# A change to a kernel

A Trainium2 kernel in raw Bass. Each change is traced through the code before it is run; then its result is given, and at the end why.

## The inputs

From the reference program:

~~~python
kernel_name = 'mk_seq_postln_d1_jaxref_r4_80aa3b'
~~~

The reference program's inputs, by name, type and shape:

~~~text
L0_attn_x: float32 [8, 512, 256]
L0_attn_ln1_w: float32 [256]
L0_attn_ln1_b: float32 [256]
L0_attn_Wqk: float32 [64, 256]
L0_attn_bqk: float32 [64]
L0_attn_Wv: float32 [512, 256]
L0_attn_bv: float32 [512]
L0_attn_Wg: float32 [512, 256]
L0_attn_bg: float32 [512]
L0_attn_Wo: float32 [256, 512]
L0_attn_bo: float32 [256]
L0_attn_ln2_w: float32 [256]
L0_attn_ln2_b: float32 [256]
L0_attn_gamma: float32 [4, 64]
L0_attn_beta: float32 [4, 64]
L0_attn_pos_emb: float32 [65]
L0_ffn_Wfc_s: float32 [256, 1024]
L0_ffn_bfc_s: float32 [1024]
L0_ffn_Wproj_s: float32 [1024, 256]
L0_ffn_bproj_s: float32 [256]
L0_ffn_Wr: float32 [256, 8]
L0_ffn_Wfc: float32 [8, 256, 1024]
L0_ffn_bfc: float32 [8, 1024]
L0_ffn_Wproj: float32 [8, 1024, 256]
L0_ffn_bproj: float32 [8, 256]
~~~

## The kernel

This version passes the check below. Parts that the changes do not touch are left out, as marked.

~~~python
from contextlib import ExitStack
import numpy as np
import concourse.bass as bass
from concourse import mybir
F32 = mybir.dt.float32
F32R = mybir.dt.float32r
BF16 = mybir.dt.bfloat16
I32 = mybir.dt.int32
U32 = mybir.dt.uint32
ALU = mybir.AluOpType
ACT = mybir.ActivationFunctionType
AX = mybir.AxisListType.X
P = 128
B, T, D = 8, 512, 256
N = B * T
QK = 64
E = 512
G = 64
MAX_REL = 32
HID = 1024
NE = 8
KD = D // P
KE = E // P
KH = HID // P
TT = T // P
NT = N // P
S = 512
ST = S // P
# ... lines 29 to 35 stand in the diff
ROUTED = BIG + SMALL
assert ROUTED % 2 == 0
SLOTS = UNITS * HS
# ... lines 39 to 44 left out
def is_int(n):
    return isinstance(n, int)
# ... lines 47 to 52 left out
def need(engine, sem, n):
    if not is_int(n) or n > 0:
        engine.wait_ge(sem, n)
class Links:
    def __init__(self, engine, sem):
        self.engine, self.sem, self.base, self.k, self.loop = engine, sem, 0, 0, None
# ... lines 59 to 64 left out
    def at(self, base):
        self.base, self.k = base, 0
# ... lines 67 to 91 left out
def build(nc, a, out):
    ctx = ExitStack()
    def sem(name):
        return ctx.enter_context(nc.semaphore(name))
    XHL = nc.dram_tensor("x1_parts", (B, P, 2 * KD * T), F32, kind="Internal").ap()
    X1D = nc.dram_tensor("x1_rows", (N, D), F32, kind="Internal").ap()
    XS = nc.dram_tensor("slot_rows", (SLOTS, ROW), F32, kind="Internal").ap()
    YY = nc.dram_tensor("expert_results", (2 * N, D), F32, kind="Internal").ap()
    with ctx:
        keep = lambda n, s, t: ctx.enter_context(nc.sbuf_tensor("k_" + n, s, t))
        ident = keep("ident", [P, P], F32)
        ones2 = keep("ones2", [2, P], F32R)
# ... lines 104 to 106 left out
        SHW = 1 - FIRST % 2
        wfc1 = [keep(f"wfc1{p}", [P, KD, HID], F32R) for p in "hl"]
        wpj1 = [keep(f"wpj1{p}", [P, KH, D], F32R) for p in "hl"]
        bfc = [keep(f"bfc{i}", [P, KH], F32) for i in range(2)]
# ... lines 111 to 117 stand in the diff
        experts(nc, a, out, locals())
# ... lines 119 to 125 stand in the diff
        sb = lambda n, s, t=F32: ctx.enter_context(nc.sbuf_tensor("s_" + n, s, t))
        sem = lambda n: ctx.enter_context(nc.semaphore(n))
        pair = lambda n, s: [sb(n + p, s, F32R) for p in "hl"]
# ... lines 129 to 131 left out
        bias = sb("bias", [P, G])
        ln2 = sb("ln2", [P, 2, D])
        wr = sb("wr", [P, KD, NE])
        wqk, wv, wg, wo = (pair(n, s) for n, s in (("wqk", [P, 2, KD, P]), ("wv", [P, KD, E]),
# ... lines 136 to 144 left out
        xT = sb("xT", [P, KD, T])
        v = sb("v", [P, TT, E])
        qk = sb("qk", [P, 2, T])
        qkr = sb("qkr", [P, 2, T])
        heads = sb("heads", [P, 2, T])
        kT = sb("kT", [P, TT, P])
        att = sb("att", [P, TT, P])
# ... lines 152 to 158 stand in the diff
        x1T = sb("x1T", [P, KD, T])
        x1h, x1l = pair("x1", [P, KD, T])
# ... lines 161 to 163 left out
        half = sb("half", [P, 2 * TT], I32)
        raw = wstage[:, :, :].rearrange("p a n -> p (a n)")
# ... lines 166 to 171 stand in the diff
        ld_w = [sem(f"{n}_loaded") for n in ("wv", "wqk", "wg", "wo")]
        ld_x, ld_r = sem("x_loaded"), sem("residual_loaded")
        ld_s = sem("shared_weights_loaded")
        filled = sem("slots_emptied")
        wh_rd, wl_rd, split_s = sem("weights_hi_ready"), sem("weights_lo_ready"), sem("shared_weights_split")
# ... lines 177 to 179 left out
        o_mm, o_ev, g_mm, g_ev = (sem(n) for n in ("o_product", "o_evacuated", "gate_product", "gate_ready"))
# ... lines 181 to 186 left out
        x1h_rd, x1l_rd, sh_st, x1_st = (sem(n) for n in ("x1h_ready", "x1l_ready", "parts_stored", "x1_stored"))
        tab_rd, z_scaled = sem("tables_ready"), sem("z_scaled")
        block = ctx.enter_context(nc.Block())
        x_view = a["x"].rearrange("(b t p) d -> b p t d", b=B, p=P)
        x1_view = X1D.rearrange("(b t p) d -> b p t d", b=B, p=P)
        EMPTYINGS = B - 2
        EMPTY_ROWS = SLOTS // P // EMPTYINGS
# ... lines 194 to 209 left out
        def _(sp):
            sp.dma_start(x_in[:, :, :], bidx(x_view, 0)).then_inc(ld_x, 16)
            def load(done, *pairs):
                for dst, src in pairs:
                    sp.dma_start(dst, src).then_inc(done, 16)
# ... lines 215 to 223 left out
            load(ld_c, (ln2[:, :, :], a["ln2"]), (wr[:, :, :], a["wr"]), (empty[:, :], a["empty"]),
                 (bfc[SHW][:, :], a["bfc"][NE]), (bpj_raw[SHW][:, :], a["bproj"][NE]))
            skew = a["ext"][G - 1:G - 1 + (2 * G - 2) * G].rearrange("(j n) -> j n", n=2 * G - 2)[:, 0:G]
            for h in range(2):
                sp.dma_start(bias[h * G:(h + 1) * G, :], skew).then_inc(ld_c, 16)
            def step(b):
                main, ahead, o, last = stages(b)
                if o:
                    need(sp, res_used, b - 1)
                    sp.dma_start(x_res[:, :, :], bidx(x_view, b - 1)).then_inc(ld_r, 16)
                c = b - 2
                if last:
                    sp.wait_ge(x1_rd, c + 1)
                    sp.dma_start(bidx(x1_view, c), x1[:, :, :]).then_inc(x1_st, 16)
# ... lines 238 to 244 left out
                if last:
                    dst = XHL[bass.ds(c, 1)].rearrange("b p n -> (b p) n")
                    sp.wait_ge(x1h_rd, 2 * c + 2)
                    sp.dma_start(dst[:, 0:KD * T], x1h[:, :, :].bitcast(F32).rearrange("p k n -> p (k n)")).then_inc(sh_st, 16)
                    sp.wait_ge(x1l_rd, 2 * c + 2)
                    sp.dma_start(dst[:, KD * T:], x1l[:, :, :].bitcast(F32).rearrange("p k n -> p (k n)")).then_inc(sh_st, 16)
                if is_int(b) and b == 0:
                    sp.wait_ge(ld_c, 16 * CONSTS)
                if not is_int(b) or b < EMPTYINGS:
                    dst = XS.rearrange("(q p r) w -> q p r w", p=P, r=EMPTY_ROWS)[bass.ds(b, 1)].rearrange("q p r w -> (q p) r w")
                    sp.dma_start(dst, empty[:, :].rearrange("p (o w) -> p o w", o=1).to_broadcast([P, EMPTY_ROWS, ROW])).then_inc(filled, 16)
                if is_int(b) and b == 0:
# ... lines 257 to 267 stand in the diff
        @block.gpsimd
        def _(pool):
            nc.gpsimd.memset(lgT[:, :], 0.0)
            nc.gpsimd.memset(att[:, :, :], 0.0).then_inc(tab_rd, 1)
            pool.wait_ge(ld_s, 16)
            for c in range(2):
                w = (wfc1, wpj1)[c]
                src = wstage[:, c, :].rearrange("p (k n) -> p k n", k=w[0].shape[1])
                nc.gpsimd.tensor_scalar(w[0][:, :, :], src, 1.0, 0.0, ALU.mult, ALU.add).then_inc(split_s, 1)
                pool.wait_ge(split_s, 2 * c + 1)
                nc.gpsimd.tensor_tensor(w[1][:, :, :], src, w[0][:, :, :].bitcast(F32), ALU.subtract).then_inc(split_s, 1)
# ... lines 279 to 293 left out
            pool.wait_ge(split_s, 4)
        @block.scalar
        def _(act):
            copy = lambda o, i: nc.scalar.activation(o, i, ACT.Copy)
            def weights_hi(n):
                act.wait_ge(ld_w[n], 16)
                copy(weights[n][0][:], raws[n]).then_inc(wh_rd, 1)
            def x_transposed(b):
                for c in range(KD):
                    act.wait_ge(xT_mm, 2 * b + c + 1)
                    nc.scalar.activation(xT[:, c, :], bank[(7, 0)[c]][:, :], ACT.Identity, scale=vec[:, L1W + c:L1W + c + 1],
                                         bias=vec[:, L1B + c:L1B + c + 1]).then_inc(xT_ev, 1)
# ... lines 306 to 313 stand in the diff
                    act.wait_ge(kT_mm, b + 1)
                    copy(kT[:, :, :].rearrange("p t (o n) -> p t o n", o=2),
                         bank[4][:, :].rearrange("p (t o n) -> p t o n", t=TT, o=2)[:, :, 1:2, :].to_broadcast([P, TT, 2, QK])).then_inc(kT_ev, 1)
                if main:
# ... lines 318 to 323 stand in the diff
                if main:
                    for s in range(2):
                        act.wait_ge(q_mm, 2 * b + s + 1)
                        need(act, qkr_rd, 2 * (b - 1) + s + 1)
                        nc.scalar.activation(qk[:, s, :], bank[4 + s][:, :], ACT.Silu,
                                             bias=vec[:, BQK + s:BQK + s + 1]).then_inc(q_ev, 1)
                    if is_int(b) and b == 0:
                        for m in range(KE):
                            act.wait_ge(g_mm, 4 * b + m + 1)
                            nc.scalar.activation(u[:, m, :], bank[m][:, :], ACT.Silu,
                                                 bias=vec[:, BG + m:BG + m + 1]).then_inc(g_ev, 1)
                        keys()
                    else:
                        keys()
                        for m in range(KE):
                            act.wait_ge(g_mm, 4 * b + m + 1)
                            nc.scalar.activation(u[:, m, :], bank[m][:, :], ACT.Silu,
                                                 bias=vec[:, BG + m:BG + m + 1]).then_inc(g_ev, 1)
                    act.wait_ge(kv_mm, b + 1)
                    nc.scalar.activation(kvh[:, :], bank[6][:, :], ACT.Copy, scale=1.0 / T).then_inc(kv_ev, 1)
# ... lines 344 to 349 stand in the diff
                        need(act, x1l_rd, 2 * (c - 1) + k + 1)
                        copy(x1T[:, k, :], bank[4 + k][:, :]).then_inc(x1T_ev, 1)
                    need(act, sh_st, 32 * c)
                    for k in range(KD):
                        act.wait_ge(x1T_ev, 2 * c + k + 1)
                        copy(x1h[:, k, :], x1T[:, k, :]).then_inc(x1h_rd, 1)
                if main:
# ... lines 357 to 365 stand in the diff
            for n in (1, 2, 3):
                weights_hi(n)
            steps(act, step, end=B + 3)
        @block.vector
        def _(dve):
            link = Links(dve, dve_own)
            tt = nc.vector.tensor_tensor
# ... lines 373 to 389 left out
            def xT_rest(b):
                for c in range(KD):
                    dve.wait_ge(xTh_rd, 2 * b + c + 1)
                    tt(xTl[:, c, :], xT[:, c, :], xTh[:, c, :].bitcast(F32), ALU.subtract).then_inc(xTl_rd, 1)
            def two_rows(dst, src, n, before=0):
                need(dve, tab_rd, before)
                link(nc.vector.tensor_copy(row_h[:, 0:n], src))
# ... lines 397 to 404 stand in the diff
                        dve.wait_ge(o_ev, 4 * B)
                        link(tt(z[:, :, :], z[:, :, :], ln2[:, 0:1, :].to_broadcast([P, TT, D]), ALU.mult))
                        dve.wait_ge(res_rd, B)
                        tt(z[:, :, :], z[:, :, :], x_res[:, :, :], ALU.add).then_inc(res_used, 1)
                    dve.wait_ge(res_used, c + 1)
                    stats([z[:, t, :] for t in range(TT)], TT)
# ... lines 411 to 423 stand in the diff
                        last_i = tt(qkr[:, s, :], qk[:, s, :], rope[:, s, :], ALU.mult)
                        last_i.then_inc(qkr_rd, 1)
# ... lines 426 to 431 left out
                if o:
                    yo = [bank[6 + t // 2][:, t % 2 * D:t % 2 * D + D] for t in range(TT)]
                    stats(yo, TT, lambda t: t % 2 or dve.wait_ge(o_mm, 2 * (b - 1) + t // 2 + 1))
# ... lines 435 to 459 left out
                def x1_rest():
                    for k in range(KD):
                        dve.wait_ge(x1h_rd, 2 * c + k + 1)
                        tt(x1l[:, k, :], x1T[:, k, :], x1h[:, k, :].bitcast(F32), ALU.subtract).then_inc(x1l_rd, 1)
                def rest(m):
                    dve.wait_ge(uh_rd, 4 * b + m + 1)
                    tt(ul[:, m, :], u[:, m, :], uh[:, m, :].bitcast(F32), ALU.subtract).then_inc(ul_rd, 1)
                if main:
                    for m in range(KE):
                        dve.wait_ge(u_mm, 4 * b + m + 1)
                        tt(u[:, m, :], u[:, m, :], bank[1 + m][:, :], ALU.mult).then_inc(u_ml, 1)
                        if m:
                            rest(m - 1)
                        elif last:
# ... lines 474 to 480 stand in the diff
            x_normed(0)
            def weights_lo(n):
                dve.wait_ge(wh_rd, n + 1)
                tt(weights[n][1][:], raws[n], weights[n][0][:].bitcast(F32), ALU.subtract).then_inc(wl_rd, 1)
# ... lines 485 to 513 left out
        def _(pe):
            mm, tr = nc.tensor.matmul, nc.tensor.transpose
            def three(o, wh, wl, xh, xl, start, stop):
                mm(o, wh, xl, start=start, stop=False)
                mm(o, wl, xh, start=False, stop=False)
                return mm(o, wh, xh, start=False, stop=stop)
            def transposes(src, banks, done):
                for c in range(KD):
# ... lines 522 to 531 stand in the diff
                    pe.wait_ge(xTh_rd, 2 * b + 2)
                    pe.wait_ge(xTl_rd, 2 * b + 2)
                    for t in range(TT):
                        if t:
                            need(pe, u_ml, 4 * (b - 1) + t)
                        cols = slice(t * P, (t + 1) * P)
                        mm(bank[t][:, :], ones2[:, :], bv2[:, :], start=True, stop=False)
                        for k in range(KD):
                            last_i = three(bank[t][:, :], xTh[:, k, cols], xTl[:, k, cols], wv[0][:, k, :], wv[1][:, k, :],
                                           False, k == KD - 1)
                        last_i.then_inc(v_mm, 1)
                if not is_int(b) or b >= 3:
                    pe.wait_ge(lt_ev, b - 2)
                    for t in range(TT):
                        last_i = tr(bank[7][:, t * P:(t + 1) * P], lgT[:, t * P:(t + 1) * P], ident[:, :])
# ... lines 547 to 584 left out
                def gate():
                    if at(0):
                        pe.wait_ge(wl_rd, 3)
                    for m in range(KE):
                        pe.wait_ge(v_ev, 4 * b + m + 1)
                        rows = slice(m * P, (m + 1) * P)
                        for k in range(KD):
                            last_i = three(bank[m][:, :], wg[0][:, k, rows], wg[1][:, k, rows], xTh[:, k, :], xTl[:, k, :],
                                           k == 0, k == KD - 1)
                        last_i.then_inc(g_mm, 1)
                if main:
# ... lines 596 to 599 left out
                    for t in range(TT):
                        last_i = mm(bank[6][:, :], kT[:, t, :], v[:, t, :], start=t == 0, stop=t == TT - 1)
                    last_i.then_inc(kv_mm, 1)
                if ahead:
                    pe.wait_ge(xn_ready, b + 2)
                    need(pe, o_ev, 4 * b)
                    pe.wait_ge(g_ev, 4 * b + 1)
# ... lines 607 to 612 stand in the diff
                        pe.wait_ge(x1T_ev, 2 * c)
                    transposes(x1, (4, 5), x1T_mm)
                if main:
                    pe.wait_ge(kvl_rd, b + 1)
                    pe.wait_ge(lq_rd, 16 * b + 16)
                    for m in range(KE):
# ... lines 619 to 622 left out
                        rows = slice(m * P, (m + 1) * P)
                        out = bank[1 + m]
                        mm(out[:, :], kvh[:, rows], lq[:, :], start=True, stop=False)
                        mm(out[:, :], kvl[QK:P, rows], lq[QK:P, :], start=False, stop=False)
                        for t in range(TT):
# ... lines 628 to 633 stand in the diff
                    pe.wait_ge(x1l_rd, 2 * c + 2)
                    if ahead:
                        pe.wait_ge(xT_ev, 2 * (b + 1) + 1)
                    if at(B):
                        pe.wait_ge(o_ev, 4 * B)
                    if at(B + 1):
                        pe.wait_ge(lg_ev, c)
# ... lines 641 to 646 stand in the diff
            pe.wait_ge(tab_rd, 2)
            steps(pe, step, end=B + 3)
STEP_LINKS = 33
SMALL_LINKS = 3
BLOCK_LINKS = 11
# ... lines 652 to 658 stand in the diff
        sem = lambda n: ctx.enter_context(nc.semaphore(n))
        SHW = shared["SHW"]
        wfc = [[sb(f"wfc0{p}", [P, KD, HID], F32R) for p in "hl"]]
        wpj = [[sb(f"wpj0{p}", [P, KH, D], F32R) for p in "hl"]]
        wfc.insert(SHW, wfc1)
# ... lines 664 to 670 stand in the diff
        hh = [sb(f"hh{i}", [P, S], F32R) for i in range(RING)]
        hl = [sb(f"hl{i}", [P, S], F32R) for i in range(RING)]
        y = sb("y", [P, ST, D])
        dest = [sb(f"dest{i}", [P, ST], I32) for i in range(2)]
# ... lines 675 to 689 left out
        trib = sb("trib", [P, 2, P], BF16)
        st = sb("mst", [P, 2 * TT, 6])
# ... lines 692 to 706 stand in the diff
        meta_rd = sem("slots_meta_ready")
        acc_rd = sem("acc_ready")
# ... lines 709 to 715 left out
        x1_view = X1D.rearrange("(t p) d -> p t d", p=P)
# ... lines 717 to 737 left out
        AFTER = [(-1, 1), (-1, 3), (-1, 4), (-1, 6), (-1, 7), (0, 1), (0, 3), (0, 4), (0, 5), (0, 6)]
        SUMS = {(LATE[-1] + n, j): piece for (n, j), piece in zip(AFTER, PIECES)}
# ... lines 740 to 746 stand in the diff
            blocks_fn(FIRST + 1, side(1), WITH_T, 0, r=1, r_next=2)
            for first, rounds, small in ((2, (BIG - 3) // 2, False), (BIG + 1, (SMALL - 3) // 2, True)):
# ... lines 749 to 757 left out
        def _(sp):
            def parts(n, i):
# ... lines 760 to 769 stand in the diff
                parts(n, n % 2)
            sp.wait_ge(own_rd, 1)
            def expert(r, i, small=False):
                e = sp.value_load(owner[0:1, bass.ds(r, 1)], min_val=0, max_val=NE - 1)
                w = a["wall"][bass.ds(e, 1)].rearrange("e p a n -> (e p) a n")
                for c in range(2):
                    need(sp, w_rd[c], r * 4)
                    sp.dma_start(wstage[:, c, :], w[:, c, :]).then_inc(ld_w[c], 16)
                    if c == 0:
# ... lines 779 to 784 left out
                        src = xs_view[0][bass.ds(r, 1)] if nt == ST else xs_view[1][bass.ds(r - BIG, 1)]
# ... lines 786 to 808 left out
            for b in range(B):
                for k in (1, 0):
                    if b >= PAIRS:
                        sp.wait_ge(*((o_rd, (b - PAIRS + 1) * TT) if k == 0 else (yy_rd, b - PAIRS + 1)))
                    src = yy_view[k].rearrange("p (b t) d -> b p t d", t=TT)[b]
                    sp.dma_start(pairs[b % PAIRS][:, k * TT * D:(k + 1) * TT * D].rearrange("p (t d) -> p t d", t=TT),
                                 src).then_inc(ld_y[b % PAIRS], 16)
            sp.wait_ge(last_rd, TT)
            sp.dma_start(out_view[B - 1], acc[:, (B - 1) * TT:, :]).then_inc(o_out, 16)
            sp.wait_ge(o_out, 16 * B)
        @block.gpsimd
        def _(pool):
# ... lines 821 to 826 stand in the diff
                nc.gpsimd.tensor_scalar(rows[:, :, D], cst[:, TOK:TOK + NT], 1.0, float(k * N), ALU.mult, ALU.add)
                nc.gpsimd.tensor_scalar(rows[:, :, D + 1], cnt[:, 4 + k, :], 1.0, 0.0, ALU.mult, ALU.add).then_inc(rows_rd, 1)
                pool.wait_ge(rows_rd, k + 1)
                for t in range(NT):
                    pool.indirect_dma_start(XS, bass.IndirectOffsetOnAxis(pos[k][:, t:t + 1].bitcast(U32), 0),
                                            rows[:, t, :], None).then_inc(sent[k], 16)
# ... lines 833 to 909 left out
        def _(dve):
# ... lines 911 to 923 left out
            def choose(k):
                link(red(cnt[:, 2 + k, :], over_experts(rt[0][:, :, :]), AX, ALU.max))
                link(tt(rt[2][:, :, :], rt[0][:, :, :], per_expert(cnt[:, 2 + k, :]), ALU.is_equal))
                link(tt(rt[2][:, :, :], rt[2][:, :, :], per_token(cst[:, KEY:KEY + NE]), ALU.mult))
                link(red(cnt[:, 6, :], over_experts(rt[2][:, :, :]), AX, ALU.max))
                link(tt(choice[k][:, :, :], rt[2][:, :, :], per_expert(cnt[:, 6, :]), ALU.is_equal))
                if k == 0:
                    link(stt(rt[0][:, :, :], choice[0][:, :, :], -2.0, rt[0][:, :, :], ALU.mult, ALU.add))
            def gates():
                tt(both[:, :], choice[0][:, :, :].rearrange("p e t -> p (e t)"), choice[1][:, :, :].rearrange("p e t -> p (e t)"),
                   ALU.add).then_inc(both_rd, 1)
                link(tt(cnt[:, 7, :], cnt[:, 2, :], cnt[:, 3, :], ALU.add))
                link(nc.vector.reciprocal(cnt[:, 7, :], cnt[:, 7, :]))
                for k in range(2):
                    last = tt(cnt[:, 4 + k, :], cnt[:, 2 + k, :], cnt[:, 7, :], ALU.mult)
# ... lines 939 to 945 stand in the diff
                link(nc.vector.tensor_tensor_scan(rt[2][:, :, :].rearrange("p e t -> p (e t)"), cst[:, GO_ON:GO_ON + NE * NT],
                                                  rt[1][:, :, :].rearrange("p e t -> p (e t)"), 0.0, ALU.mult, ALU.add))
# ... lines 948 to 992 left out
            def split_piece(r, i, piece, small):
# ... lines 994 to 1004 left out
                tt(w[1], src, w[0].bitcast(F32), ALU.subtract).then_inc(w_rd[c], 1)
            def slots_meta(r, i, small):
# ... lines 1007 to 1013 left out
                link(nc.vector.tensor_copy(row_h[:, 0:D], bpj_raw[i][:, :]))
                link(tt(row_t[:, 0:D], bpj_raw[i][:, :], row_h[:, 0:D].bitcast(F32), ALU.subtract))
                link(ts(row_t[:, 0:D], row_t[:, 0:D], mask2[:, 1:2], None, ALU.mult))
                stt(bpj[i][:, :], row_h[:, 0:D].bitcast(F32), mask2[:, 0:1], row_t[:, 0:D], ALU.mult, ALU.add).then_inc(bpj_rd, 1)
# ... lines 1018 to 1025 stand in the diff
                    dve.wait_ge(ld_acc, 16)
                for t in range(ST):
                    tok = bass.ds((n - ROUTED if late(n) else n) * ST + t, 1)
                    x1 = acc[:, tok, :] if late(n) else rows[:, tok, 0:D]
                    tt(acc[:, tok, :].rearrange("p o d -> p (o d)"), yb[i][t // 2][:, t % 2 * D:t % 2 * D + D],
                       x1.rearrange("p o d -> p (o d)"), ALU.add).then_inc(acc_rd, 1)
            def total(piece, batch_rows):
                for b in batch_rows:
                    sums = pairs[b % PAIRS]
                    if piece == "sum":
                        dve.wait_ge(yy_rd, b + 1)
                        if b >= FIRST:
                            dve.wait_ge(acc_rd, b * TT + TT)
# ... lines 1039 to 1049 left out
                if piece == "rstd":
# ... lines 1051 to 1055 left out
                    stt(mean[:, now], m_now[:, at], -1.0, r_now[:, at], ALU.mult, ALU.mult).then_inc(st_rd, 1)
            def tokens(n, i, plan, bank0, r=None, r_next=None, small=False):
                for k, (kind, j) in enumerate(plan):
                    cols = slice(0, P * (ST if r is None else size(r, small)))
                    if kind == "T":
                        cols = slice(0, size(r_next, small) * P)
                        dve.wait_ge(xh_rd, r_next * 2 + j + 1)
                        tt(xl[1 - i][:, j, cols], fcb[(bank0 + k) % 4][:, cols], xh[1 - i][:, j, cols].bitcast(F32), ALU.subtract).then_inc(xl_rd, 1)
                        continue
                    dve.wait_ge(hh_rd, n * KH + j + 1)
                    tt(hl[j % RING][:, cols], h[j % 2][:, cols], hh[j % RING][:, cols].bitcast(F32), ALU.subtract).then_inc(hl_rd, 1)
                    if is_int(n) and (n, j) in beside:
# ... lines 1068 to 1073 stand in the diff
                        total(*SUMS[n, j])
                    if r_next is not None:
                        split_piece(r_next, 1 - i, j, small)
                if r_next is not None:
                    slots_meta(r_next, 1 - i, small)
            def counted(n, *args, **kw):
# ... lines 1080 to 1083 left out
                else:
                    kw.setdefault("small", False)
                    first = 2 if kw.get("r") is None else FIRST + (BIG + 1 if kw["small"] else 2)
# ... lines 1087 to 1107 left out
        def _(pe):
            mm = nc.tensor.matmul
            def project(n, i, j, r, small):
                w = buffer(n, i, r)
                pe.wait_ge(hl_rd, n * KH + j + 1)
                if j == 0:
# ... lines 1114 to 1117 left out
                    if late(n) and n < LATE[0] + 2:
                        pe.wait_ge(y_ev, tiles(n - FIRST - 1, False))
                    elif late(n):
                        pe.wait_ge(acc_rd, (n - 1 - ROUTED) * ST)
                    elif r is None or (is_int(r) and r < 2):
# ... lines 1123 to 1129 stand in the diff
                    cols = slice(t * P, (t + 1) * P)
                    if j == 0:
                        mm(o, ones2[:, :], bpj[w][:, :], start=t % 2 == 0, stop=False, skip_group_check=True)
                    hs = (hh[j % RING], hl[j % RING], hh[j % RING])
                    for p, ws in enumerate((1, 0, 0)):
                        last = mm(o, hs[p][:, cols], wpj[w][ws][:, j, :], start=False,
                                  stop=j == KH - 1 and p == 2, skip_group_check=True)
# ... lines 1137 to 1143 stand in the diff
                        okind, oj = plan[k - 4]
                        if okind == "fc":
# ... lines 1146 to 1152 stand in the diff
                        else:
                            pe.wait_ge(xl_rd, r * 2 + oj + 1)
                    b = fcb[(bank0 + k) % 4]
# ... lines 1156 to 1162 left out
                    if j == 0:
                        if r is None:
                            pe.wait_ge(ld_xT[i], ((n - ROUTED if late(n) else n) - i) * 16 + 32)
# ... lines 1166 to 1171 left out
                    cols = slice(0, P * (ST if r is None else size(r, small)))
                    for c in range(KD):
                        for p, (ws, xs) in enumerate(((0, xl), (1, xh), (0, xh))):
# ... lines 1175 to 1189 stand in the diff
                            project(n - 1, 1 - i, KH - 2 + j, None, small)
                        else:
                            project(n - 1, 1 - i, KH - 2 + j, None if is_int(r) and r == 0 else r - 1, small)
# ... lines 1193 to 1220 left out
def layout(i):
    f = {k: np.asarray(v) for k, v in i.items()}
    A, F = "L0_attn_", "L0_ffn_"
    halves = lambda x: np.concatenate([x[..., QK // 2:], x[..., :QK // 2]], -1)
    twice = lambda x, y: np.stack([np.concatenate([x, y]), np.concatenate([halves(x), halves(y)])], 1)
    chunks = lambda x: x.reshape(-1, P, x.shape[-1]).transpose(1, 0, 2)
# ... lines 1227 to 1231 left out
    rows = np.zeros((2, 2, E), np.float32)
# ... lines 1233 to 1239 left out
    bfc = np.concatenate([f[F + "bfc"], f[F + "bfc_s"][None]]).reshape(NE + 1, KH, P).transpose(0, 2, 1)
# ... lines 1241 to 1255 left out
~~~

## The check

Each version is built for the chip and then run in the instruction-level simulator with its race detector on. The run must end, and the outputs must be finite and agree with the reference within bounds. A version can fail by a data race, a semaphore race, a deadlock, NaN or inf, wrong values, a read of memory that it has not written, or a refusal by the build. The simulator fills memory that was never written with NaN and refuses most reads of bytes that still belong to an earlier tile.

## Change 1, to the kernel above

~~~diff
--- before.py
+++ after.py
@@ -29,7 +29,7 @@
 HS = S // 2
 HT = HS // P
 SHARED = N // S
-FIRST = SHARED - 3
+FIRST = SHARED - 2
 UNITS = (2 * N - NE) // HS + NE
 BIG = (UNITS - NE) // 2
 SMALL = UNITS - 2 * BIG
@@ -111,7 +111,9 @@
         bpj_raw = [keep(f"bpj_raw{i}", [2, D], F32) for i in range(2)]
         bpj = [keep(f"bpj{i}", [2, D], F32R) for i in range(2)]
         xTh, xTl = [keep(f"xT{p}", [P, KD, T], F32R) for p in "hl"]
+        uh = keep("uh", [P, KE, T], F32R)
         ld_xT = [sem(f"parts_loaded{i}") for i in range(2)]
+        fc_mm, h_ev, hh_rd, hl_rd, pj_mm = (sem(n) for n in ("fc_product", "h_ready", "hh_ready", "hl_ready", "proj_product"))
         row_t = keep("row_t", [2, E], F32)
         row_h = keep("row_h", [2, E], F32R)
         attention(nc, a, locals())
@@ -119,7 +121,8 @@
 def attention(nc, a, shared):
     ident, ones2, mask2, logits = (shared[k] for k in ("ident", "ones2", "mask2", "logits"))
     wstage, wfc1, wpj1, bpj_raw, bpj = (shared[k] for k in ("wstage", "wfc1", "wpj1", "bpj_raw", "bpj"))
-    row_t, row_h, xTh, xTl, ld_xT = (shared[k] for k in ("row_t", "row_h", "xTh", "xTl", "ld_xT"))
+    row_t, row_h, xTh, xTl, uh, ld_xT = (shared[k] for k in ("row_t", "row_h", "xTh", "xTl", "uh", "ld_xT"))
+    fc_mm, h_ev, hh_rd, hl_rd, pj_mm = (shared[k] for k in ("fc_mm", "h_ev", "hh_rd", "hl_rd", "pj_mm"))
     bfc, SHW = shared["bfc"], shared["SHW"]
     XHL, X1D, XS = shared["XHL"], shared["X1D"], shared["XS"]
     with ExitStack() as ctx:
@@ -152,7 +155,7 @@
         kvh, kvl = pair("kv", [P, E])
         lq = sb("lq", [P, T], F32R)
         u = sb("u", [P, KE, T])
-        uh, ul = pair("u", [P, KE, T])
+        ul = sb("ul", [P, KE, T], F32R)
         z = sb("z", [P, TT, D])
         lgT = sb("lgT", [P, T])
         x1 = sb("x1", [P, TT, D])
@@ -166,6 +169,8 @@
         raw_v, raw_g = raw[:, 0:1024].rearrange("p (k n) -> p k n", k=KD), raw[:, 1024:2048].rearrange("p (k n) -> p k n", k=KD)
         raw_qk = raw[:, 2048:2560].rearrange("p (s k n) -> p s k n", s=2, k=KD)
         raw_o = raw[:, 2560:3584].rearrange("p (k n) -> p k n", k=KE)
+        e_h = [xT[:, k, :] for k in range(KD)]
+        e_hh, e_hl = ([w[i][:, k, :] for i in range(2) for k in range(KD)] for w in (wg, wv))
         raw_bv, raw_bo = raw[0:2, 3584:3584 + E], shared["bpj_raw"][1 - SHW]
         bank = [ctx.enter_context(nc.psum_tensor(f"bank{i}", [P, 512], F32)) for i in range(8)]
         ld_v0, ld_c0, ld_c1, ld_c = sem("norm_consts_loaded"), sem("bias_rows_loaded"), sem("rope_loaded"), sem("consts_loaded")
@@ -257,11 +262,11 @@
                     sp.wait_ge(wl_rd, 4)
                     sp.dma_start(wstage[:, :, :], a["wall"][NE]).then_inc(ld_s, 16)
             steps(sp, step, B - 2)
-            sp.wait_ge(g_mm, 4 * B)
-            sp.wait_ge(sh_st, 32)
-            src = XHL[0].rearrange("p (q n) -> p q n", q=2)
-            for q, dst in enumerate((xTh, xTl)):
-                sp.dma_start(dst[:, :, :].bitcast(F32).rearrange("p k n -> p (k n)"), src[:, q, :]).then_inc(ld_xT[0], 16)
+            for n, (done, dst) in enumerate((((g_mm, 4 * B), (xTh[:, :, :], xTl[:, :, :])), ((o_mm, 2 * B), (uh[:, 0:KD, :], uh[:, KD:, :])))):
+                sp.wait_ge(*done)
+                sp.wait_ge(sh_st, 32 * (n + 1))
+                for q in range(2):
+                    sp.dma_start(dst[q].bitcast(F32), XHL[n].rearrange("p (q k n) -> q p k n", q=2, k=KD)[q]).then_inc(ld_xT[n], 16)
             sp.wait_ge(x1_st, 16 * B)
             sp.wait_ge(sh_st, 32 * B)
             sp.wait_ge(filled, 16 * EMPTYINGS)
@@ -306,8 +311,19 @@
                 for c in range(KD):
                     act.wait_ge(xT_ev, 2 * b + c + 1)
                     copy(xTh[:, c, :], xT[:, c, :]).then_inc(xTh_rd, 1)
+            def expert_chunk(j):
+                act.wait_ge(fc_mm, j + 1)
+                need(act, hl_rd, j - 1)
+                nc.scalar.activation(e_h[j % 2], bank[j % 2][:, :], ACT.Gelu_apprx_tanh, bias=bfc[SHW][:, j:j + 1]).then_inc(h_ev, 1)
+                act.wait_ge(h_ev, j + 1)
+                need(act, pj_mm, j - 3)
+                copy(e_hh[j % 4], e_h[j % 2]).then_inc(hh_rd, 1)
+            def beside(*chunks):
+                for j in chunks:
+                    expert_chunk(j)
             def step(b):
                 main, ahead, o, last = stages(b)
+                at = lambda n: is_int(b) and b == n
                 def keys():
                     act.wait_ge(heads_rd, 2 * b + 2)
                     copy(lq[QK:P, :], heads[QK:P, 0, :]).then_inc(lqh_rd, 1)
@@ -318,6 +334,8 @@
                     for t in range(TT):
                         act.wait_ge(v_mm, 4 * b + t + 1)
                         nc.scalar.activation(v[:, t, :], bank[t][:, :], ACT.Silu).then_inc(v_ev, 1)
+                if at(B + 2):
+                    beside(7)
                 if not is_int(b) or b >= 3:
                     act.wait_ge(lg_mm, b - 2)
                     copy(logits[:, bass.ds((b - 3) * TT, TT), :], bank[7][:, :].rearrange("p (t n) -> p t n", t=TT)[:, :, 0:NE]).then_inc(lg_ev, 1)
@@ -344,6 +362,8 @@
                 if ahead:
                     x_transposed(b + 1)
                 c = b - 2
+                if at(B):
+                    beside(0, 1)
                 if last:
                     for k in range(KD):
                         act.wait_ge(x1T_mm, 2 * c + k + 1)
@@ -357,9 +377,15 @@
                     for m in range(KE):
                         act.wait_ge(u_ml, 4 * b + m + 1)
                         copy(uh[:, m, :], u[:, m, :]).then_inc(uh_rd, 1)
+                if at(B):
+                    beside(2)
+                if at(B + 1):
+                    beside(6)
                 if last:
                     act.wait_ge(lt_mm, c + 1)
                     copy(lgT[0:NE, :], bank[7][0:NE, :]).then_inc(lt_ev, 1)
+                if at(B):
+                    beside(3, 4, 5)
             weights_hi(0)
             act.wait_ge(ld_v0, 32)
             x_transposed(0)
@@ -397,8 +423,13 @@
                 link(tt(row_t[:, 0:n], src, row_h[:, 0:n].bitcast(F32), ALU.subtract))
                 link(nc.vector.tensor_scalar(row_t[:, 0:n], row_t[:, 0:n], mask2[:, 1:2], None, ALU.mult))
                 stt(dst, row_h[:, 0:n].bitcast(F32), mask2[:, 0:1], row_t[:, 0:n], ALU.mult, ALU.add).then_inc(tab_rd, 1)
+            def beside(*chunks):
+                for j in chunks:
+                    dve.wait_ge(hh_rd, j + 1)
+                    tt(e_hl[j % 4], e_h[j % 2], e_hh[j % 4].bitcast(F32), ALU.subtract).then_inc(hl_rd, 1)
             def step(b):
                 main, ahead, o, last = stages(b)
+                at = lambda n: is_int(b) and b == n
                 c = b - 2
                 if last:
                     if is_int(c) and c == B - 1:
@@ -411,13 +442,19 @@
                 if ahead:
                     dve.wait_ge(ld_x, 16 * (b + 2))
                     stats([x_in[:, t, :] for t in range(TT)], 0)
+                if at(B + 1):
+                    beside(3)
                 if ahead or last:
                     rstd(0 if ahead else TT, 2 * TT if last else TT)
+                if at(B + 1):
+                    beside(4)
                 if last:
                     need(dve, x1_st, 16 * c)
                     for t in range(TT):
                         last_i = norm(x1[:, t, :], z[:, t, :], TT + t)
                     last_i.then_inc(x1_rd, 1)
+                if at(B + 1):
+                    beside(5)
                 if main:
                     for s in range(2):
                         dve.wait_ge(q_ev, 2 * b + s + 1)
@@ -474,7 +511,10 @@
                             x1_rest()
                     rest(KE - 1)
                 elif last:
+                    if at(B):
+                        beside(0, 1)
                     x1_rest()
+                    beside(*((2,) if at(B) else (6, 7)))
             dve.wait_ge(ld_x, 16)
             stats([x_in[:, t, :] for t in range(TT)], 0)
             rstd(0, TT)
@@ -522,10 +562,39 @@
                     for t in range(TT):
                         last = tr(bank[banks[c]][:, t * P:(t + 1) * P], src[:, t, c * P:(c + 1) * P], ident[:, :])
                     last.then_inc(done, 1)
+            def fc(j):
+                if j == 0:
+                    pe.wait_ge(ld_xT[0], 32)
+                    pe.wait_ge(split_s, 4)
+                    pe.wait_ge(tab_rd, 5)
+                need(pe, h_ev, j - 1)
+                rows = slice(j * P, (j + 1) * P)
+                for k in range(KD):
+                    last_i = three(bank[j % 2][:, :], wfc1[0][:, k, rows], wfc1[1][:, k, rows], xTh[:, k, :], xTl[:, k, :],
+                                   k == 0, k == KD - 1)
+                last_i.then_inc(fc_mm, 1)
+            def proj(j):
+                pe.wait_ge(hl_rd, j + 1)
+                for t in range(TT):
+                    out = bank[2 + t // 2][:, t % 2 * D:t % 2 * D + D]
+                    cols = slice(t * P, (t + 1) * P)
+                    if j == 0:
+                        mm(out, ones2[:, :], bpj[SHW][:, :], start=t % 2 == 0, stop=False, skip_group_check=True)
+                    for p, (hs, w) in enumerate(((e_hh, 1), (e_hl, 0), (e_hh, 0))):
+                        last_i = mm(out, hs[j % 4][:, cols], wpj1[w][:, j, :], start=False, stop=j == KH - 1 and p == 2,
+                                    skip_group_check=True)
+                last_i.then_inc(pj_mm, 1)
+            def beside(*chunks):
+                for j in chunks:
+                    fc(j)
+                    if j >= 2:
+                        proj(j - 2)
             def step(b):
                 main, ahead, o, last = stages(b)
                 c = b - 2
                 at = lambda n: is_int(b) and b == n
+                if at(B + 2):
+                    fc(KH - 1)
                 if main:
                     if at(0):
                         pe.wait_ge(wl_rd, 1)
@@ -607,6 +676,8 @@
                     transposes(xn, (7, 0), xT_mm)
                 if main:
                     pe.wait_ge(att_rd, b + 1)
+                if at(B):
+                    beside(0, 1)
                 if last:
                     pe.wait_ge(x1_rd, c + 1)
                     if not main:
@@ -628,6 +699,10 @@
                             cols = slice(t * P, (t + 1) * P)
                             last_i = mm(out[:, cols], v[:, t, rows], att[:, t, :], start=False, stop=t == TT - 1)
                         last_i.then_inc(u_mm, 1)
+                if at(B):
+                    beside(2)
+                if at(B + 1):
+                    beside(6)
                 if last:
                     if at(2):
                         pe.wait_ge(tab_rd, 5)
@@ -641,6 +716,11 @@
                     for k in range(KD):
                         last_i = three(bank[7][0:NE, :], wrh[:, k, :], wrl[:, k, :], x1h[:, k, :], x1l[:, k, :], k == 0, k == KD - 1)
                     last_i.then_inc(lt_mm, 1)
+                if at(B):
+                    beside(3, 4, 5)
+                if at(B + 2):
+                    for j in (5, 6, 7):
+                        proj(j)
             pe.wait_ge(ld_v0, 32)
             pe.wait_ge(xn_ready, 1)
             transposes(xn, (7, 0), xT_mm)
@@ -652,7 +732,8 @@
 def experts(nc, a, out, shared):
     ident, ones2, mask2, logits = (shared[k] for k in ("ident", "ones2", "mask2", "logits"))
     wstage, wfc1, wpj1, bfc, bpj_raw, bpj = (shared[k] for k in ("wstage", "wfc1", "wpj1", "bfc", "bpj_raw", "bpj"))
-    row_t, row_h, xTh, xTl, ld_xT = (shared[k] for k in ("row_t", "row_h", "xTh", "xTl", "ld_xT"))
+    row_t, row_h, xTh, xTl, uh, ld_xT = (shared[k] for k in ("row_t", "row_h", "xTh", "xTl", "uh", "ld_xT"))
+    fc_mm, h_ev, hh_rd, hl_rd, pj_mm = (shared[k] for k in ("fc_mm", "h_ev", "hh_rd", "hl_rd", "pj_mm"))
     XHL, X1D, XS, YY = (shared[k] for k in ("XHL", "X1D", "XS", "YY"))
     with ExitStack() as ctx:
         sb = lambda n, s, t=F32: ctx.enter_context(nc.sbuf_tensor("s_" + n, s, t))
@@ -664,7 +745,7 @@
         wpj.insert(SHW, wpj1)
         rows = sb("rows", [P, NT, ROW])
         acc = sb("acc", [P, NT, D])
-        xh, xl = [xTh, sb("blk_xh", [P, KD, S], F32R)], [xTl, sb("blk_xl", [P, KD, S], F32R)]
+        xh, xl = [xTh, uh[:, 0:KD, :]], [xTl, uh[:, KD:, :]]
         xb = sb("xb", [P, ST, ROW])
         RING = 4
         h = [sb(f"h{i}", [P, S]) for i in range(2)]
@@ -692,15 +773,17 @@
         m_now, r_now, var, tmp = (sb(n, [P, 2 * TT]) for n in ("m_now", "r_now", "mvar", "mtmp"))
         half = sb("mhalf", [P, 2 * TT], I32)
         mean, rs = sb("mmean", [P, NT]), sb("mrs", [P, NT])
-        fcb = [ctx.enter_context(nc.psum_tensor(f"fc_bank{i}", [P, 512], F32)) for i in range(4)]
-        yb = [[ctx.enter_context(nc.psum_tensor(f"y_bank{i}{k}", [P, 512], F32)) for k in range(2)] for i in range(2)]
-        ld_c, ld_rows = sem("route_consts_loaded"), sem("rows_loaded")
+        psum = lambda n: ctx.enter_context(nc.psum_tensor(n, [P, 512], F32))
+        fcb, yb = [], []
+        for i in range(2):
+            fcb += [psum(f"fc_bank{2 * i + k}") for k in range(2)]
+            yb.append([psum(f"y_bank{i}{k}") for k in range(2)])
+        ld_c, ld_rows, ld_rows0 = sem("route_consts_loaded"), sem("rows_loaded"), sem("first_rows_loaded")
         ld_acc = sem("acc_loaded")
         ld_w = [sem(f"expert_{n}_loaded") for n in ("fc", "pj")]
         ld_b, ld_xb, ld_y = [sem(f"expert_biases_loaded{i}") for i in range(2)], sem("slots_loaded"), [sem(f"results_loaded{i}") for i in range(PAIRS)]
         whi_rd = [sem(f"expert_{n}_hi_ready") for n in ("fc", "pj")]
         w_rd, bpj_rd = [sem(f"expert_{n}_split") for n in ("fc", "pj")], sem("expert_bias_split")
-        fc_mm, h_ev, hh_rd, hl_rd, pj_mm = (sem(n) for n in ("fc_product", "h_ready", "hh_ready", "hl_ready", "proj_product"))
         t_mm, xh_rd, xl_rd = sem("slots_transposed"), sem("slots_hi_ready"), sem("slots_lo_ready")
         y_ev, y_out = sem("y_evacuated"), sem("results_scattered")
         cum_rd, tri_rd, st_rd = sem("counts_read"), sem("masks_ready"), sem("statistics_ready")
@@ -740,7 +823,7 @@
         NORMS = {(LATE[-1] + n, j): b for b, (n, j) in enumerate([(-1, 6), (-1, 7), (0, 1), (0, 3), (0, 5), (0, 6)])}
         POOL_ADDS = (2, 3, 4, 5)
         def order(blocks_fn, engine):
-            for n in range(FIRST - 1):
+            for n in range(1, FIRST - 1):
                 blocks_fn(n, n % 2, PLAIN, 0)
             blocks_fn(FIRST - 1, (FIRST - 1) % 2, FIRST_T, 0, r_next=0)
             blocks_fn(FIRST, side(0), WITH_T, 2, r=0, r_next=1)
@@ -760,10 +843,10 @@
                 src = XHL[bass.ds(n, 1)].rearrange("b p (q n) -> (b p) q n", q=2)
                 for q, dst in enumerate((xh, xl)):
                     sp.dma_start(dst[i][:, :, :].bitcast(F32).rearrange("p k n -> p (k n)"), src[:, q, :]).then_inc(ld_xT[i], 16)
+            sp.dma_start(rows[:, 0:ST, 0:D], x1_view[:, 0:ST, :]).then_inc(ld_rows0, 16)
             sp.dma_start(cst[:, :], a["route"]).then_inc(ld_c, 16)
             sp.dma_start(tri[:, :, :], a["tri"]).then_inc(ld_c, 16)
-            parts(1, 1)
-            sp.dma_start(rows[:, :, 0:D], x1_view).then_inc(ld_rows, 16)
+            sp.dma_start(rows[:, ST:, 0:D], x1_view[:, ST:, :]).then_inc(ld_rows, 16)
             sp.dma_start(acc[:, FIRST * ST:, :], x1_view[:, FIRST * ST:, :]).then_inc(ld_acc, 16)
             for n in range(2, FIRST):
                 sp.wait_ge(fc_mm, (n - 1) * KH)
@@ -821,6 +904,7 @@
             for k in range(2):
                 if k == 0:
                     pool.wait_ge(own_rd, 1)
+                    pool.wait_ge(ld_rows0, 16)
                     pool.wait_ge(ld_rows, 16)
                 else:
                     pool.wait_ge(sent[0], 16 * NT)
@@ -939,7 +1023,7 @@
                 link(last)
             def counts():
                 dve.wait_ge(cum_mm, 1)
-                c = yb[1][0]
+                c = yb[0][0]
                 nc.vector.tensor_copy(rt[3][:, :, :].rearrange("p e t -> p (e t)"), c[:, 0:NE * NT])
                 link(nc.vector.tensor_copy(rt[1][:, :, :].rearrange("p e t -> p (e t)"), c[:, NE * NT:]))
                 nc.vector.tensor_copy(cnt[:, 6, 0:1], rt[1][:, 0, 0:1]).then_inc(cum_rd, 1)
@@ -1018,8 +1102,8 @@
             def masks():
                 dve.wait_ge(ld_c, 32)
                 nc.vector.tensor_copy(trib[:, :, :], tri[:, :, :]).then_inc(tri_rd, 1)
-            beside = {(0, 0): lambda: choose(1), (0, 1): gates, (0, 3): counts, (0, 4): starts, (0, 5): slots_in_blocks,
-                      (0, 6): slots, (1, 0): owners}
+            beside = {(1, 0): lambda: choose(1), (1, 1): gates, (1, 4): counts, (1, 5): starts, (1, 6): slots_in_blocks,
+                      (1, 7): slots, (2, 0): owners}
             def shared_result(n, i):
                 dve.wait_ge(pj_mm, (n + 1) * KH)
                 if late(n):
@@ -1068,6 +1152,8 @@
                         beside[n, j]()
                     if j == 2 and (r is None or (is_int(r) and r == 0)) and not (is_int(n) and n in (0, LATE[0])):
                         if is_int(n) and n == 1:
+                            dve.wait_ge(ld_rows0, 16)
+                        if is_int(n) and n == 2:
                             dve.wait_ge(ld_rows, 16)
                         shared_result(n - 1, 1 - i)
                     if is_int(n) and (n, j) in SUMS:
@@ -1123,7 +1209,7 @@
                         need(pe, acc_rd, (n - 1) * ST)
                     else:
                         pe.wait_ge(y_ev, tiles(r - 1, small))
-                    if is_int(n) and n == 1:
+                    if is_int(n) and n == 2:
                         pe.wait_ge(cum_rd, 1)
                 for t in range(ST if r is None else size(r, small)):
                     o = yb[i][t // 2][:, t % 2 * D:t % 2 * D + D]
@@ -1137,7 +1223,6 @@
                 last.then_inc(pj_mm, 1)
             def tokens(n, i, plan, bank0, r=None, r_next=None, small=False):
                 w = buffer(n, i, r)
-                first = is_int(n) and n == 0
                 before = PLAIN if r is None else FIRST_T if is_int(r) and r == 0 else WITH_T
                 for k, (kind, j) in enumerate(plan):
                     if k >= 4:
@@ -1146,7 +1231,7 @@
                             pe.wait_ge(h_ev, n * KH + oj + 1)
                         else:
                             pe.wait_ge(xl_rd, r_next * 2 + oj + 1)
-                    elif not first:
+                    else:
                         okind, oj = before[k - 4]
                         if okind == "fc":
                             pe.wait_ge(h_ev, (n - 1) * KH + oj + 1)
@@ -1175,15 +1260,16 @@
                             last = mm(b[:, cols], wfc[w][ws][:, c, rows_], xs[i][:, c, cols], start=c == 0 and p == 0,
                                       stop=c == KD - 1 and p == 2)
                     last.then_inc(fc_mm, 1)
-                    if first and j == 3:
+                    if is_int(n) and n == 1 and j == 4:
                         pe.wait_ge(both_rd, 1)
                         pe.wait_ge(tri_rd, 1)
-                        c = yb[1][0]
+                        c = yb[0][0]
+                        pe.wait_ge(acc_rd, ST)
                         mm(c[:, 0:NE * NT], trib[:, 0, :], both[:, :], start=True, stop=True)
                         mm(c[:, NE * NT:], trib[:, 1, :], both[:, :], start=True, stop=True).then_inc(cum_mm, 1)
                     if j >= 2:
                         project(n, i, j - 2, r, small)
-                    elif not first:
+                    elif not (is_int(n) and n == 1):
                         if is_int(n) and n == LATE[0]:
                             project(n - 1, 1 - i, KH - 2 + j, ROUTED - 1, small)
                         elif r is None:
~~~

### Trace

1. Hunks in order.
- `FIRST`: SHARED = 4096/512 = 8, so 5 becomes 6.
- `build`: `uh` and `fc_mm, h_ev, hh_rd, hl_rd, pj_mm` become shared. `attention` unpacks them and keeps only `ul` local.
- `e_h` aliases `xT`; `e_hh`/`e_hl` alias `wg`/`wv`.
- SP after its steps: loads of XHL[0] into xTh/xTl and XHL[1] into `uh`, counted on ld_xT[0] and ld_xT[1].
- ACT, DVE, PE: `beside(...)` chunks at b = 8, 9, 10, with banks 0,1 for fc and 2,3 for proj.
- `experts`: unpacking, xh/xl over `uh`, PSUM allocation order, ld_rows0, shared blocks from n = 1, counts in yb[0][0], routing work moved one block later, PE `first` removed.

2. Step ranges. B = 8. ACT and PE run `steps(..., end=B + 3)`, so b reaches 10. SP runs `steps(sp, step, B - 2)`. The body of `steps` is left out, so how far does SP go? Printed SP code after the call waits `sp.wait_ge(x1_st, 16 * B)` and `sp.wait_ge(sh_st, 32 * B)`. The printed increments of those two semaphores are SP's own `if last:` stores in `step`, with c = b - 2, one store on x1_st and two on sh_st per c. Reaching 128 and 256 needs c = 0..7, hence b up to 9, inside that call. Those waits pass in the version before the change, so the call covers b = 9. The third argument fits a bound on the dynamic loop, since `not is_int(b) or b < EMPTYINGS` with EMPTYINGS = 6 empties a slot group for every dynamic b.

3. When are the new parts loads issued? The `for n, (done, dst)` loop stands after `steps(sp, step, B - 2)` in SP's program. SP must first pass step b = 8 (c = 6: `sp.wait_ge(x1_rd, c + 1)` = 7, `x1h_rd` 14, `x1l_rd` 14) and step b = 9 (x1_rd 8, x1h_rd 16, x1l_rd 16). A queue's own waits hold the instructions behind them, so ld_xT[0] gets nothing before x1l_rd is 16. Its other increments, in `parts`, belong to `experts`, called after `attention` returns.

4. Who waits for ld_xT[0]? PE at b = 8: `if at(B): beside(0, 1)` calls fc(0), which does `pe.wait_ge(ld_xT[0], 32)`. This stands before `if last: pe.wait_ge(x1_rd, c + 1)` and `transposes(x1, (4, 5), x1T_mm)` for c = 6. Can x1h_rd reach 14 without those transposes? ACT writes x1T only after `act.wait_ge(x1T_mm, 2 * c + k + 1)`, 13 for c = 6, k = 0, and x1h after that. PE has not issued those transposes. So x1h_rd stays at 12, while SP in step b = 8 waits for 14.

5. The ring, with values: PE in fc(0) needs ld_xT[0] >= 32. SP issues that load only after step b = 8 passes x1h_rd >= 14. ACT gives 14 only after x1T_mm >= 14. PE gives that only after fc(0). ACT closes a second ring: its `if at(B): beside(0, 1)` waits fc_mm >= 1 before the x1T copies of c = 6. DVE adds a third: its `beside(0, 1)` waits hh_rd >= 1 before `x1_rest()`, which supplies x1l_rd.

6. Could the load have been placed inside SP's step? Lines 238 to 244 are left out of SP's `step`, but the diff changes nothing there, and in the version before, the only ld_xT[0] increments in `attention` are at the removed loop. That position was harmless then: no engine in `attention` read XHL[0]'s parts; only `experts` did. The new fc(0) moves the read ahead of the load's producers.

7. Remaining places. Does fc(0) overwrite live PSUM? Bank 0 last held gate m = 0 of b = 7, read before g_ev; banks 1 to 4 hold u of b = 7, read by DVE before u_ml. The o product, whose lines are left out, precedes by position as far as shown; the matter does not change the ring.

8. Is overlaying `wg`/`wv` legal? Each is [P, KD, E] with E = 512, so `w[i][:, k, :]` is [P, 512], four slots from hi/lo by k. ACT writes e_hh[0] after fc_mm 1. PE matmuls complete in program order, and fc(0) follows the b = 7 gate on PE, so the old weights are consumed. DVE writes e_hl[0] into `wv` after hh_rd 1, equally later than the last v product.

9. Chunk ring of four: `need(act, pj_mm, j - 3)` at j = 4 asks for proj(0), which PE issues in beside(2) after fc(2). At j = 5, `need(act, hl_rd, j - 1)` = 4 is DVE's chunk 3 at b = 9. That sits before DVE's c = 7 norm, so no additional cycle appears from it alone. PE's proj(3) in beside(3, 4, 5) needs the same hl_rd 4.

10. sh_st thresholds 32 and 64: ACT holds x1h with `need(act, sh_st, 32 * c)`, so stores of c + 1 cannot start until 32*(c+1) has arrived; an early count from a later store is excluded.

11. `experts` counts: n = 2 uses i = 0 and waits (2 - 0)*16 + 32 = 64 = 32 from `attention` plus 32 from parts(2, 0). n = 1 waits (1 - 1)*16 + 32 = 32 on ld_xT[1]. PSUM order gives fc 0,1; y[0] 2,3; fc 4,5; y[1] 6,7, so the block-0 result is left in the banks that yb[0] takes. The count matmuls into yb[0][0] wait `acc_rd` >= ST = 4, after that result is read. The counts and the bank numbers agree.

12. Weighing: the ring of steps 4 and 5 is certain on every schedule, because each edge is program order on an engine or a printed wait, and no other increment supplies ld_xT[0]. It lies in the tail of `attention`, before any `experts` block. One unseen piece is `steps`, whose reach on SP is fixed by the closing x1_st and sh_st waits. The forecast is that PE, SP, ACT and DVE stop at b = 8 and the run deadlocks.

Verdict before the run: it deadlocks (chance of passing: 5 in 100).

### Result

The version deadlocked.

~~~text
DeadlockException: Deadlock detected!
simulate(): machine quiescent with 15 timeline(s) still parked — deadlock:
  Core 0: ACT waits for PE, PE waits for SP, SP waits for ACT.
  The program has branches, so an instruction said to be still to come may never run.
  Core 0: ACT is stuck at I-576 (Activation, kernel.py:317): fc_product (Sem102) is 0 and must be >= 1. 
~~~

## Why change 1 failed

Another version passed the same check. Against the failing version (the hunks that bear on the fault; 5 others are left out):

~~~diff
--- before.py
+++ after.py
@@ -231,8 +231,16 @@
             skew = a["ext"][G - 1:G - 1 + (2 * G - 2) * G].rearrange("(j n) -> j n", n=2 * G - 2)[:, 0:G]
             for h in range(2):
                 sp.dma_start(bias[h * G:(h + 1) * G, :], skew).then_inc(ld_c, 16)
+            def first_parts(n):
+                done, dst = (((g_mm, 4 * B), (xTh[:, :, :], xTl[:, :, :])), ((o_mm, 2 * B), (uh[:, 0:KD, :], uh[:, KD:, :])))[n]
+                sp.wait_ge(*done)
+                sp.wait_ge(sh_st, 32 * (B - 2))
+                for q in range(2):
+                    sp.dma_start(dst[q].bitcast(F32), XHL[n].rearrange("p (q k n) -> q p k n", q=2, k=KD)[q]).then_inc(ld_xT[n], 16)
             def step(b):
                 main, ahead, o, last = stages(b)
+                if is_int(b) and b >= B:
+                    first_parts(b - B)
                 if o:
                     need(sp, res_used, b - 1)
                     sp.dma_start(x_res[:, :, :], bidx(x_view, b - 1)).then_inc(ld_r, 16)
@@ -262,11 +270,6 @@
                     sp.wait_ge(wl_rd, 4)
                     sp.dma_start(wstage[:, :, :], a["wall"][NE]).then_inc(ld_s, 16)
             steps(sp, step, B - 2)
-            for n, (done, dst) in enumerate((((g_mm, 4 * B), (xTh[:, :, :], xTl[:, :, :])), ((o_mm, 2 * B), (uh[:, 0:KD, :], uh[:, KD:, :])))):
-                sp.wait_ge(*done)
-                sp.wait_ge(sh_st, 32 * (n + 1))
-                for q in range(2):
-                    sp.dma_start(dst[q].bitcast(F32), XHL[n].rearrange("p (q k n) -> q p k n", q=2, k=KD)[q]).then_inc(ld_xT[n], 16)
             sp.wait_ge(x1_st, 16 * B)
             sp.wait_ge(sh_st, 32 * B)
             sp.wait_ge(filled, 16 * EMPTYINGS)
~~~

The message gives the ring ACT, PE, SP and names one wait: `fc_product` is 0, which is ACT's `act.wait_ge(fc_mm, j + 1)` in `expert_chunk(0)`, reached from `if at(B): beside(0, 1)` before the x1T copies of c = 6. PE likely stands in `fc(0)` at `pe.wait_ge(ld_xT[0], 32)`, ahead of `transposes(x1, (4, 5), x1T_mm)`. SP issues that load only after `steps(sp, step, B - 2)`, so it likely stands in step b = 8 at `sp.wait_ge(x1h_rd, 2 * c + 2)` = 14, with `x1h_rd` at 12: the ACT copies that raise it come after `beside(0, 1)`.

The repair deletes the loop behind `steps` and calls `first_parts(b - B)` at the start of step b. At b = 8 it needs `g_mm` 32, counted in b = 7, and `sh_st` 32 * 6 = 192, the stores of c = 0 to 5, already issued. The load then precedes the blocked stores. This cures the ring.

The rule comes from the code: each engine executes its waits in program order. A chip would hang too (not run): the Trainium skill's page on debugging hangs lists an unsatisfiable set of semaphore waits as a cause.

The trace in hindsight. The forecast was right. Steps 3 to 5 decided it: the load stood behind SP's wait for 14 while `x1h_rd` stayed at 12. Step 2 inferred SP's reach without the body of `steps`; the repair's two-entry `first_parts(b - B)` for b = 8 and 9 agrees with it. Step 8 took the shape of `wg` from its slices, since its declaration is partly left out. Step 7 left the o product's lines open, and step 11 assumed that the PSUM allocations of `attention` and `experts` land on the same banks; this deadlock settles neither.

To carry over. When a consumer's wait moves earlier in a software pipeline, check that the load it waits for is not issued, in its queue's program order, behind a wait that the consumer's own later work must satisfy.
